# A change to a kernel

A Trainium2 kernel in raw Bass. Each change is traced through the code before it is run; then its result is given, and at the end why.

## The inputs

From the reference program:

~~~python
kernel_name = 'mk_hybrid_d2_jaxref_r8_87a45f'
~~~

The reference program's inputs, by name, type and shape:

~~~text
L0_attn_a_x: float32 [4, 1024, 128]
L0_attn_a_ln_g: float32 [128]
L0_attn_a_ln_b: float32 [128]
L0_attn_a_w_qkv: float32 [128, 384]
L0_attn_a_b_qkv: float32 [384]
L0_attn_a_w_rel: float32 [8, 16]
L0_attn_a_w_out: float32 [128, 128]
L0_attn_a_b_out: float32 [128]
L0_attn_b_rms_w: float32 [128]
L0_attn_b_in_W: float32 [128, 512]
L0_attn_b_in_b: float32 [512]
L0_attn_b_conv_w: float32 [256, 4]
L0_attn_b_conv_b: float32 [256]
L0_attn_b_A_log: float32 [256, 16]
L0_attn_b_dbc_W: float32 [256, 48]
L0_attn_b_dbc_b: float32 [48]
L0_attn_b_dup_W: float32 [16, 256]
L0_attn_b_dup_b: float32 [256]
L0_attn_b_out_W: float32 [256, 128]
L0_attn_b_out_b: float32 [128]
L0_ffn_router_w: float32 [8, 128]
L0_ffn_w13: float32 [8, 128, 512]
L0_ffn_w2: float32 [8, 256, 128]
L1_attn_a_Wq: float32 [128, 128]
L1_attn_a_bq: float32 [128]
L1_attn_a_Wk: float32 [128, 128]
L1_attn_a_bk: float32 [128]
L1_attn_a_Wv: float32 [128, 128]
L1_attn_a_bv: float32 [128]
L1_attn_a_Wg: float32 [128, 3]
L1_attn_a_bg: float32 [3]
L1_attn_a_Wo: float32 [128, 128]
L1_attn_a_bo: float32 [128]
L1_attn_b_q_proj_w: float32 [128, 128]
L1_attn_b_k_proj_w: float32 [128, 128]
L1_attn_b_v_proj_w: float32 [128, 128]
L1_attn_b_b_proj_w: float32 [4, 128]
L1_attn_b_q_conv_w: float32 [128, 4]
L1_attn_b_k_conv_w: float32 [128, 4]
L1_attn_b_v_conv_w: float32 [128, 4]
L1_attn_b_fir_w3: float32 [128, 3]
L1_attn_b_fir_w7: float32 [128, 7]
L1_attn_b_fir_w15: float32 [128, 15]
L1_attn_b_fir_w31: float32 [128, 31]
L1_attn_b_gate_w1: float32 [256, 152]
L1_attn_b_gate_b1: float32 [256]
L1_attn_b_gate_w2: float32 [24, 256]
L1_attn_b_gate_b2: float32 [24]
L1_attn_b_gate_log_temp: float32 [4]
L1_attn_b_alpha_stat: float32 [6]
L1_attn_b_o_norm_w: float32 [32]
L1_attn_b_o_proj_w: float32 [128, 128]
L1_ffn_w1_w: float32 [512, 128]
L1_ffn_w1_s: float32 [512]
L1_ffn_w2_w: float32 [512, 128]
L1_ffn_w2_s: float32 [512]
L1_ffn_h1_w: float32 [512, 512]
L1_ffn_h1_s: float32 [512]
L1_ffn_h2_w: float32 [512, 512]
L1_ffn_h2_s: float32 [512]
L1_ffn_w3_w: float32 [128, 512]
L1_ffn_w3_s: float32 [128]
~~~

## The kernel

This version passes the check below. Parts that the changes do not touch are left out, as marked.

~~~python
from collections import Counter, defaultdict
from contextlib import ExitStack
import itertools
import math
import numpy as np
import concourse.bass as bass
from concourse import mybir
F32 = mybir.dt.float32
BF16 = mybir.dt.bfloat16
F16 = mybir.dt.float16
U32 = mybir.dt.uint32
ALU = mybir.AluOpType
ACT = mybir.ActivationFunctionType
AX_X = mybir.AxisListType.X
P = 128
B, T, D = 4, 1024, 128
TILES = B * T // P
TPB = T // P
BANK = 512
CHUNKS = B * T // BANK
TPC = BANK // P
HALVES = T // BANK
# ... lines 23 to 27 left out
    def one(self):
        self.sent += 1
        return self.sem, 1
    def dma(self):
        self.sent += 16
        return self.sem, 16
    def at(self, n):
        return self.sem, self.base + n
# ... lines 36 to 42 left out
        made = []
# ... lines 44 to 54 left out
    made = 0
# ... lines 56 to 77 left out
        self.slots, self.n, self.over = slots, 0, Counter()
        self.before = [None] * len(slots)
    def take(self, by):
        at = self.n % len(self.slots)
        self.n += 1
        self.over[by] += 1
        earlier, self.before[at] = self.before[at], (by, self.over[by])
# ... lines 85 to 87 left out
        self.slot, self.n, self.earlier, self.over = slot, n, earlier, over
def wait_empty(pe, use, empty):
    if use.earlier:
        by, count = use.earlier
        pe.wait_ge(*empty[by].at(count))
class Banks:
    def __init__(self):
        self.n, self.before = Counter(), {}
# ... lines 96 to 106 left out
        for piece, after in zip(chain, chain[1:]):
            then[piece].append(after)
    for piece, needed in needs.items():
# ... lines 110 to 144 left out
        for begin, which, piece, part in ready:
# ... lines 146 to 155 left out
        _, which, begin, piece, part, filled = min(possible)
# ... lines 157 to 160 left out
        for one in names.split():
# ... lines 162 to 171 left out
        if frees(piece) in taken:
# ... lines 173 to 176 left out
def product_of_halves(pe, out, left, right, first=True, last=True):
    pairs = ((left[0], right[0]), (left[0], right[1]), (left[1], right[0]))
    for i, (a, b) in enumerate(pairs):
        made = pe.matmul(out, a, b, start=first and i == 0, stop=last and i == 2)
    return made
def banks(psum, n, first=0):
    return [psum[:, i, :] for i in range(first, first + n)]
class Norm:
    def __init__(self, net, sbuf, ring, xn, xT, second_eps=None, twice=None, gain=None, shift=None, held=TILES,
                 known=False):
        self.known = int(known)
        self.net, self.ring, self.xn, self.xT = net, ring, xn, xT
        self.second_eps, self.twice, self.gain, self.shift, self.held = second_eps, twice, gain, shift, held
# ... lines 190 to 201 left out
        for half in range(HALVES):
# ... lines 203 to 321 left out
HEADS = 16
# ... lines 323 to 326 left out
GROUP = 4
GROUPS = HEADS // GROUP
# ... lines 329 to 339 left out
        def sbuf(what, shape, dtype=F32):
            return stack.enter_context(nc.sbuf_tensor("attn_" + what, shape, dtype))
# ... lines 342 to 345 left out
        SLOTS = 2
# ... lines 347 to 357 left out
        gain = sbuf("gain", [P, 2])
# ... lines 359 to 362 left out
        ones = sbuf("ones", [1, P])
# ... lines 364 to 367 left out
        xT = sbuf("xT", [P, B * T])
# ... lines 369 to 379 left out
        mixed = sbuf("mixed", [P, 2, BANK])
# ... lines 381 to 385 left out
        xn = weights[:].rearrange("p a h (t d) -> p (a h t) d", d=P)
        norm = Norm(net, sbuf, (), xn, xT, gain=gain[:, 0:1], shift=gain[:, 1:2])
# ... lines 388 to 399 left out
        key_empty, score_empty = {"act": key_act}, {"dve": score_dve, "pe": warmed}
# ... lines 401 to 426 left out
                    yield "assemble", b + 1, 0
            if at == 2 and b + 1 < B and n in (2, 6, 10):
                yield "assemble", b + 1, 1 + n // 4
# ... lines 430 to 443 left out
                    yield "assemble", 0, g
# ... lines 445 to 491 left out
        key_ring, uses = Ring(banks(ps, 3, 4)), {}
        for piece in schedule():
# ... lines 494 to 501 left out
        one = lambda *piece: uses[piece][-1]
# ... lines 503 to 843 left out
EXPERTS, HIDDEN_E = 8, 256
EB = HIDDEN_E // P
def moe_stage(nc, net, name):
    with ExitStack() as stack:
        def sbuf(what, shape, dtype=F32):
            return stack.enter_context(nc.sbuf_tensor(f"{name}_{what}", shape, dtype))
        xn = sbuf("xn", [P, TILES, P])
        xT = sbuf("xT", [P, B * T])
# ... lines 852 to 868 left out
        ps = stack.enter_context(nc.psum_tensor(f"{name}_ps", [P, 8, BANK], F32))
        norm = Norm(net, sbuf, (), xn, xT)
# ... lines 871 to 926 left out
        uses = {}
        for piece in schedule():
# ... lines 929 to 1119 left out
RMS_EPS = 1e-6
# ... lines 1121 to 1139 left out
        chains.append([(what, b) for what in ("moments", "norm_root", "rescale", "apply", "features")])
# ... lines 1141 to 1144 left out
        first = "" if b else "first_"
        chains.append([piece for m in range(CB) for piece in
                       [("softplus", b, m), (first + "delta", b, m)]
                       + [(what, b, m, k) for k in range(2) for what in ("part", first + "rest")]])
# ... lines 1149 to 1178 left out
    for what in ("rates", "decay", "inputs", "scan", "product"):
# ... lines 1180 to 1203 left out
        return None if piece[0] in MAMBA_FILLED_BY.values() else (MAMBA_FILLED_BY.get(piece[0], piece[0]),) + piece[1:]
    return planned(chains, needs, MAMBA_COST, 0.008, {}, MAMBA_TABLE, banks_for, frees)
def mamba_stage(nc, net, known):
    with ExitStack() as stack_of:
        def sbuf(what, shape, dtype=F32):
            return stack_of.enter_context(nc.sbuf_tensor("mamba_" + what, shape, dtype))
        given = {}
        def load(what, shape, dtype=F32):
# ... lines 1212 to 1217 left out
        gain = load("gain", [P, 1])
# ... lines 1219 to 1231 left out
        xT = sbuf("xT", [P, T])
# ... lines 1233 to 1243 left out
        xn = sbuf("xn", [P, TPB, P])
        twice = sbuf("twice", [P, TPB, P])
# ... lines 1246 to 1253 stand in the diff
            "early_loaded loaded begun rates_made act_step dve_step pool_step steps_full steps_act steps_dve first_tapped x1_made "
            "raised logged first_delta first_times first_rested delta_made times_made copied rested "
# ... lines 1256 to 1276 left out
        for piece in order["pe"]:
# ... lines 1278 to 1283 left out
        with nc.Block() as block:
# ... lines 1285 to 1301 left out
                def wait_empty(use):
                    for key, count in use.earlier:
                        pe.wait_ge(*emptied[key].at(count))
# ... lines 1305 to 1378 left out
            def _(act):
# ... lines 1380 to 1415 left out
                def bc(b, i, half):
                    use = steps["bc", b, i, half]
                    _, into, bias, rows = into_of[i]
# ... lines 1419 to 1570 left out
BLOCK, PICKED = 32, 8
BLOCKS = T // BLOCK
# ... lines 1573 to 1575 left out
def sparse_stage(nc, net, known):
    with ExitStack() as stack:
        def sbuf(what, shape, dtype=F32):
            return stack.enter_context(nc.sbuf_tensor("sparse_" + what, shape, dtype))
        def internal(what, shape, dtype=F32):
            return nc.dram_tensor("sp_" + what, shape, dtype, kind="Internal").ap()
        dram = net.dram
        scale = HD ** -0.5
        SLOTS, PEAKS, PIECE = 2, 4, BANK // HD
        scratch = internal("halves", (B, 2, 2, P, T), F16)
        table_k = [internal("table_k%d" % b, (HEADS * BLOCKS, 2 * HD * BLOCK), F16) for b in range(B)]
# ... lines 1587 to 1593 stand in the diff
        gates_dram = internal("gates", (3, B * T))
        given = []
        def load(name, shape, dtype=F32, source=None):
            buffer = sbuf(name, shape, dtype)
            given.append((buffer, dram["s_" + name] if source is None else source))
# ... lines 1599 to 1607 left out
        block_sum = load("block_sum", [P, 32])
# ... lines 1609 to 1622 left out
        xT = sbuf("xT", [P, B * T])
# ... lines 1624 to 1629 left out
        means = sbuf("means", [P, 2, BLOCKS])
        mean_rows = sbuf("mean_rows", [P, 2, HEADS * BLOCKS])
        mean_rows_v = sbuf("mean_rows_v", [P, HEADS * BLOCKS])
        mean_values = sbuf("mean_values", [P, 2, GROUPS, 32])
# ... lines 1634 to 1640 stand in the diff
        score_rows = sbuf("score_rows", [GROUPS, GROUP, BLOCKS])
# ... lines 1642 to 1644 left out
        ones = sbuf("ones", [GROUPS, 1])
# ... lines 1646 to 1652 left out
        under = sbuf("under", [P, HALVES, 3, PIECE])
        gate_rows = sbuf("gate_rows", [P, HALVES, 3, PIECE])
        mixed = sbuf("mixed", [P, HALVES, BANK])
        xn = weights[:].rearrange("p a h (t d) -> p (a h t) d", d=P)
# ... lines 1657 to 1674 stand in the diff
        fill_in = net.signals("fill_in0 fill_in1")
# ... lines 1676 to 1681 left out
        key_empty = {"act": key_act, "dve": key_dve}
        score_empty = {"dve": score_dve}
        columns = lambda half: slice(half * BANK, (half + 1) * BANK)
# ... lines 1685 to 1688 left out
        PER_GROUP = 8
# ... lines 1690 to 1702 stand in the diff
                yield "v", b + 1, 0
# ... lines 1704 to 1750 stand in the diff
            yield None
            yield "split", b
        def among(work, *others):
            work, done = list(work), [0 for _ in others]
            others = [list(other) for other in others]
            for i, piece in enumerate(work):
                yield piece
                for n, other in enumerate(others):
                    while done[n] < (i + 1) * len(other) // len(work):
# ... lines 1760 to 1773 stand in the diff
                yield "assemble_picked", b + 1
# ... lines 1775 to 1793 left out
        places = {(0, 4): 12, (0, 6): 13, (1, 0): 14}
        def schedule():
# ... lines 1796 to 1804 left out
            for i in range(4):
                yield "qk", 0, i
# ... lines 1807 to 1809 left out
                yield "store", 0, n
# ... lines 1811 to 1834 stand in the diff
            def next_score():
                if scores:
                    _, g, half, unit = scores.pop(0)
                    yield "score", g, half, unit
# ... lines 1839 to 1842 left out
                        yield "turn_peaks", *waiting.pop()
# ... lines 1844 to 1850 stand in the diff
                for n in range(PER_GROUP):
# ... lines 1852 to 1885 left out
        key_ring, uses = Ring(banks(ps, 3, 4)), {}
# ... lines 1887 to 1893 stand in the diff
                 "numerators": (key_ring, "act", 2), "project": (score_ring, "dve", 1)}
        for piece in schedule():
# ... lines 1896 to 1898 left out
        one = lambda *piece: uses[piece][-1]
        with nc.Block() as block:
            @block.sync
            def _(sp):
                for n, (buffer, source) in enumerate(given):
                    sp.dma_start(buffer[:], source).then_inc(*(early_loads if n < early else loads).dma())
# ... lines 1905 to 1916 left out
                def table(b):
                    into = table_k[b].rearrange("(k h) (d s t) -> s (h d) k t", h=HEADS, s=2, d=HD)
# ... lines 1919 to 1924 left out
                def assemble(b, n):
                    if b < SLOTS:
                        return
                    slot, into = b % SLOTS, (q_stack, k_stack)[n]
                    sp.wait_ge(*key_full.at(one("exp", GROUPS * (b - SLOTS + 1) - 1, 1, 3, GROUP - 1).n))
                    sp.wait_ge(*stored[n].at(16 * (b + 1)))
                    for i, sides in enumerate(HALF_TERMS):
                        for h in range(GROUP):
# ... lines 1933 to 1959 stand in the diff
                    sp.dma_start(picked_v[b].rearrange("j (h d) t -> h j (d t)", d=HD),
                                 gathered_v[:]).then_inc(*picked_out.dma())
                def choose(b):
                    sp.wait_ge(*picked_out.at(32 * (b + 1)))
                    if b:
                        sp.wait_ge(*key_full.at(one("split", b - 1).n))
                    sp.dma_start(chosen_v[:].rearrange("p (j t) -> p j t", t=BLOCK),
                                 picked_v[b].rearrange("j p t -> p j t")).then_inc(*chosen_in.dma())
                def assemble_picked(b):
# ... lines 1969 to 1985 left out
                def below(b, half):
# ... lines 1987 to 1989 left out
                    for kind in range(2):
                        for h in range(GROUP):
                            at = 32 * h + HD
                            sp.dma_start(below_dram[b, half, kind, :, h, :].unsqueeze(0),
# ... lines 1994 to 2000 stand in the diff
                    sp.dma_start(under[:, half, 0, :], block_inverse[b, half].rearrange(
                        "h (c t) -> (h c) t", t=PIECE)).then_inc(*under_in[half].dma())
                    for k in range(3):
                        sp.dma_start(gate_rows[:, half, k, :], gates_dram[k, tokens(b, half)].rearrange(
                            "(c t) -> c t", t=PIECE).unsqueeze(0).broadcast_to(
                            [HEADS, HD, PIECE])).then_inc(*under_in[half].dma())
                def under_rows(b, half):
# ... lines 2008 to 2011 left out
                    sp.dma_start(under[:, half, 1:3, :], below_dram[b, half].rearrange(
                        "a g h (c t) -> (g h c) a t", t=PIECE)).then_inc(*under_in[half].dma())
# ... lines 2014 to 2018 left out
                def spread(b, half):
                    no = HALVES * b + half
                    sp.wait_ge(*factor_out.at(16 * (no + 1)))
                    if no:
# ... lines 2023 to 2034 stand in the diff
                    if piece in pieces:
                        pieces[piece](*at)
            @block.gpsimd
            def _(pool):
# ... lines 2039 to 2046 left out
                def qk(b, i):
# ... lines 2048 to 2057 left out
                def assemble(b, n):
# ... lines 2059 to 2066 left out
                def fetch(b):
# ... lines 2068 to 2094 left out
            def _(pe):
# ... lines 2096 to 2107 left out
                def qk(b, i):
# ... lines 2109 to 2120 left out
                def lay(b, c):
# ... lines 2122 to 2143 left out
                def block_turn(b, half):
# ... lines 2145 to 2151 left out
                def block_power(b, half, g):
                    use = one("block_power", b, half, g)
                    pe.wait_ge(*key_act.at(one("block_turn", b, half).over))
                    wait_empty(pe, use, key_empty)
                    pe.matmul(use.slot, mean_rows[:, b % 2, tile(g)], q_value[:, b % 2, columns(half)],
                              start=True, stop=False)
# ... lines 2158 to 2175 stand in the diff
                def locate(b):
                    use = one("locate", b)
                    pe.wait_ge(*ranked.at(b + 1))
                    wait_empty(pe, use, key_empty)
                    pe.matmul(use.slot[:, 0:1], top_apart[:].rearrange("g h c j -> g (h c j)"), ones[:],
                              start=True, stop=True).then_inc(*key_full.one())
                def warm(n, *step):
# ... lines 2183 to 2187 left out
                def lay_scores(b):
                    use = one("lay_scores", b)
                    pe.wait_ge(*scored.at(b + 1))
                    wait_empty(pe, use, key_empty)
                    pe.transpose(use.slot[0:GROUPS, 0:P], block_score[:], net.ident[:]).then_inc(*key_full.one())
                def split(b):
# ... lines 2194 to 2228 left out
                def score(g, half, unit):
# ... lines 2230 to 2243 left out
                def pair_of_heads(g, half, s, pair):
# ... lines 2245 to 2266 left out
                    def mask_keys(use):
                        begin = 0 if first else 1
# ... lines 2269 to 2289 left out
                def weigh(g, half, s):
                    b, head, kind = g // GROUPS, GROUP * (g % GROUPS), s // 2
# ... lines 2292 to 2321 left out
                def project(b, half):
# ... lines 2323 to 2325 left out
                    for j in range(TPC):
                        made = pe.matmul(use.slot[:, 0, tile(j)], mixed[:, half, tile(j)], w_out[:],
                                         start=True, stop=True)
# ... lines 2329 to 2336 stand in the diff
                for piece, *at in schedule():
                    if piece in pieces:
                        pieces[piece](*at)
            @block.scalar
            def _(act):
# ... lines 2342 to 2352 left out
                def qk(b, i):
# ... lines 2354 to 2374 left out
                def lay(b, c):
# ... lines 2376 to 2387 left out
                def block_turn(b, half):
                    use = one("block_turn", b, half)
                    act.wait_ge(*key_full.at(use.n))
                    act.copy(block_peak_rows[:, columns(half)], use.slot[0:2 * HEADS, :]).then_inc(*key_act.one())
                def block_power(b, half, g):
                    use = one("block_power", b, half, g)
                    if b >= 2:
                        act.wait_ge(*key_dve.at(one("block_score", b - 2, half, GROUPS - 1).over))
# ... lines 2396 to 2407 stand in the diff
                    act.copy(p_values[:, b, :, :, 0:HD], use.slot[:, 0:SELECTED].rearrange(
                        "p (j h d) -> p j h d", j=SELECTED // P, h=HEADS)).then_inc(*key_act.one())
                def turn_peaks(g, half):
# ... lines 2411 to 2414 left out
                    act.copy(peak_rows[:, at % PEAKS, :], use.slot[0:4 * GROUP, :]).then_inc(*key_act.one())
                def exp(g, half, s, h):
                    use, at = one("exp", g, half, s, h), step_no(g, half, s)
                    begin = P if s == 2 and half == 0 else 0
# ... lines 2419 to 2457 left out
            def _(dve):
                settle = Settled(dve, step)
                norm.begin(dve)
                def normalise_input(b):
                    norm.apply(dve, b)
                    if b == 0:
# ... lines 2464 to 2470 stand in the diff
                        dve.wait_ge(*early_loads.at(16 * early))
                        dve.tensor_scalar(b_qkv[:, 0:1], b_qkv[:, 0:1], scale, None, ALU.mult).then_inc(*begun.one())
# ... lines 2473 to 2490 left out
                def block_peaks(b, i):
                    use = one("block_peak", b, i)
                    dve.wait_ge(*score_full.at(use.n))
                    dve.tensor_reduce(block_peak[:, 2 * i:2 * i + 2, :], use.slot.rearrange(
                        "p j (h k) -> p j h k", k=BLOCKS), AX_X, ALU.max).then_inc(*score_dve.one())
                def block_parts(b):
                    dve.wait_ge(*score_dve.at(one("block_peak", b, 3).over))
                    if b:
                        dve.wait_ge(*key_full.at(one("block_turn", b - 1, 1).n))
                    settle(dve.tensor_scalar(block_peak_parts[:, :, :, 0], block_peak[:], -1.0, None, ALU.mult))
# ... lines 2501 to 2509 stand in the diff
                        dve.wait_ge(*key_full.at(one("block_out", b, half).n))
                    if b and half == g == 0:
                        dve.wait_ge(*scored.at(b))
                    here = powers[:, b % 2, half, g, :]
                    dve.wait_ge(*key_full.at(use.n))
# ... lines 2515 to 2525 stand in the diff
                def rank(b):
                    dve.wait_ge(*key_dve.at(one("lay_scores", b).over))
# ... lines 2528 to 2533 left out
                    if b:
                        dve.wait_ge(*key_full.at(one("locate", b - 1).n))
# ... lines 2536 to 2538 left out
                def locate(b):
# ... lines 2540 to 2545 left out
                def score(g, half, unit):
# ... lines 2547 to 2570 left out
                def project(b, half):
                    use = one("project", b, half)
                    first = b * TPB + half * TPC
                    x = net.residual[:, first:first + TPC, :].rearrange("p t d -> p (t d)")
                    dve.wait_ge(*biased.at(b + 1))
                    dve.wait_ge(*score_full.at(use.n))
# ... lines 2577 to 2583 stand in the diff
                    if piece in pieces:
# ... lines 2585 to 2587 left out
WB = WIDE // P
def ffn_stage(nc, net, name, stored=None):
    with ExitStack() as stack:
        def sbuf(what, shape, dtype=F32):
            return stack.enter_context(nc.sbuf_tensor(f"{name}_{what}", shape, dtype))
        xn = sbuf("xn", [P, TILES, P])
# ... lines 2594 to 2597 left out
        ps = stack.enter_context(nc.psum_tensor(f"{name}_ps", [P, 8, BANK], F32))
        norm = Norm(net, sbuf, (), xn, None)
# ... lines 2600 to 2645 left out
        ring, uses, splits, ended = Ring(banks(ps, 8)), {}, 0, {}
        first_split = {}
        for piece in schedule():
# ... lines 2649 to 2661 left out
        for piece in schedule():
# ... lines 2663 to 2862 left out
KH, KD, KC = 4, 32, 32
# ... lines 2864 to 2953 left out
        for _, _, k, half in scaled:
# ... lines 2955 to 2963 left out
    for no, (b, half) in enumerate(halves):
        before = halves[no - 1] if no else None
        first = ("stat", b, half, 0)
# ... lines 2967 to 2996 left out
        if piece[0] in ("cross", "keep"):
# ... lines 2998 to 3011 left out
def delta_stage(nc, net, known):
    with ExitStack() as stack:
        def sbuf(what, shape, dtype=F32):
            return stack.enter_context(nc.sbuf_tensor("delta_" + what, shape, dtype))
# ... lines 3016 to 3025 left out
        eye = load("eye", [P, KC])
# ... lines 3027 to 3037 left out
        xT = sbuf("xT", [P, B * T])
# ... lines 3039 to 3060 left out
        late = sbuf("late", [P, BANK])
# ... lines 3062 to 3071 left out
        xn = branch[:, 0:4, :].rearrange("p a (t d) -> p (a t) d", d=P)
        norm = Norm(net, sbuf, (), xn, xT, known=known)
# ... lines 3074 to 3083 left out
        columns = lambda half: slice(half * BANK, (half + 1) * BANK)
# ... lines 3085 to 3098 left out
        for piece in order["dve"]:
# ... lines 3100 to 3103 left out
        psum, uses, crosses = Banks(), {}, {}
        all_heads = ps[:, 0:CPT, 0:8 * KC].rearrange("p a (m t n) -> p a m t n", m=2, t=2)
        for piece in order["pe"]:
# ... lines 3107 to 3122 left out
        one = lambda *piece: uses[piece][-1]
# ... lines 3124 to 3170 left out
                def wait_empty(use):
                    for key, count in use.earlier:
                        pe.wait_ge(*emptied[key].at(count))
# ... lines 3174 to 3720 left out
def build_network(nc, dram, stages=STAGES):
    net = Net(nc, dram)
    with ExitStack() as stack:
        def load(name, shape):
            return stack.enter_context(nc.sbuf_tensor("w_" + name, shape, F32))
        net.residual = stack.enter_context(nc.sbuf_tensor("residual", [P, TILES, P], F32))
        net.ident = load("ident", [P, P])
        net.expert_rank = load("expert_rank", [P, EXPERTS])
        net.router = load("router", [P, EXPERTS])
        net.norm_buffers = [load("ln_" + name, shape) for name, shape in (
            ("stats", [P, TILES, 6]), ("moments", [P, TILES, 2]), ("std", [P, TILES]), ("inv", [P, TILES]), ("eps", [P, 2]))]
        net.first_in, net.rest_in = net.signals("first_in rest_in")
# ... lines 3733 to 3764 left out
def layouts(given):
    def flipped(name):
        return np.ascontiguousarray(np.asarray(given[name]).T)
    def columns(name, n=P):
        return np.ascontiguousarray(np.asarray(given[name]).reshape(-1, n).T)
# ... lines 3770 to 3837 left out
def constants():
# ... lines 3839 to 3848 left out
    bf, half = mybir.dt.np(BF16), mybir.dt.np(F16)
# ... lines 3850 to 3852 left out
    select = np.zeros((P, 2, 32), f)
    for h in range(GROUP):
        for d in range(HD):
            select[32 * h + d, 0, HD * h + d] = 1
# ... lines 3857 to 3868 stand in the diff
    own_tile = np.where(i[None, :] <= i[:, None], 0.0, MASKED)
    before = np.where(i[None, :] > i[:, None], 0.0, MASKED)
    c["s_mask_q"] = np.stack([np.full((P, P), MASKED), own_tile, before, own_tile], 1).astype(bf)
    c["s_mask_k"] = np.stack([before.T, own_tile.T, before.T, own_tile.T], 1).astype(bf)
# ... lines 3873 to 3913 left out
~~~

## The check

Each version is built for the chip and then run in the instruction-level simulator with its race detector on. The run must end, and the outputs must be finite and agree with the reference within bounds. A version can fail by a data race, a semaphore race, a deadlock, NaN or inf, wrong values, a read of memory that it has not written, or a refusal by the build. The simulator fills memory that was never written with NaN and refuses most reads of bytes that still belong to an earlier tile.

## Change 1, to the kernel above

~~~diff
--- before.py
+++ after.py
@@ -1246,8 +1246,8 @@
         ps = stack_of.enter_context(nc.psum_tensor("mamba_ps", [P, 8, BANK], F32))
         pair = lambda i: ps[:, i:i + 2, :].rearrange("p a t -> p (a t)")
         summed = pair(6)
-        norm = Norm(net, sbuf, (), xn, xT, RMS_EPS, twice, gain[:, 0:1], held=TPB)
-        x = net.residual[:].rearrange("p t d -> p (t d)", known=known)
+        norm = Norm(net, sbuf, (), xn, xT, RMS_EPS, twice, gain[:, 0:1], held=TPB, known=known)
+        x = net.residual[:].rearrange("p t d -> p (t d)")
         (early_loaded, loaded, begun, rates_made, act_step, dve_step, pool_step, steps_full, steps_act, steps_dve, first_tapped, x1_made,
          raised, logged, first_delta, first_times, first_rested, delta_made, times_made, copied, rested,
          drive_made, scanned, product_made, gathered, gated, biased) = net.signals(
@@ -1587,7 +1587,6 @@
         table_v = [internal("table_v%d" % b, (HEADS * BLOCKS, HD * BLOCK)) for b in range(B)]
         picked_k = internal("picked_k", (B, HEADS * PICKED, 2 * HD * BLOCK), F16)
         picked_v = internal("picked_v", (B, PICKED, HEADS * HD, BLOCK))
-        block_below = internal("block_below", (B, HALVES, GROUPS, GROUP, BANK))
         block_inverse = internal("block_inverse", (B, HALVES, HEADS, BANK))
         below_dram = internal("below", (B, HALVES, 2, GROUPS, GROUP, BANK))
         factor_dram = internal("factor", (B, HALVES, 3, HEADS, BANK))
@@ -1634,7 +1633,6 @@
         block_peak = sbuf("block_peak", [P, TPB, HEADS])
         block_peak_parts = sbuf("block_peak_parts", [P, TPB, HEADS, 2], F16)
         block_peak_rows = sbuf("block_peak_rows", [2 * HEADS, T], F16)
-        block_under = sbuf("block_under", [P, HALVES, PIECE])
         factor = sbuf("factor", [P, 3, BANK])
         block_sums = sbuf("block_sums", [P, HALVES, GROUPS])
         block_score = sbuf("block_score", [P, GROUPS])
@@ -1657,18 +1655,17 @@
         gates = weights[:].rearrange("p a h q -> p (a h q)")[0:3, :]
         powers = sums[:].rearrange("p a g (h q) -> p a h g q", h=HALVES)
         compressed = xT[:].rearrange("p (b t) -> p b t", b=B)
-        block_rows = mixed
         block_inverse_rows = factor[:, 0:HALVES, :]
         numerators = q_value[:].rearrange("p h (a q) -> p h a q", a=2)
         ps = stack.enter_context(nc.psum_tensor("sparse_ps", [P, 8, BANK], F32))
         out_acc = ps[:, 7, :]
         norm = Norm(net, sbuf, (), xn, xT, known=known)
         (early_loads, loads, begun, key_full, key_act, key_dve, score_full, score_dve, halved, means_made, gates_out, biased,
-         block_parts_made, block_below_out, block_below_in, block_inverted, block_inverse_out, block_inverse_in,
+         block_parts_made, block_inverse_out,
          scored, ranked, picked_out, chosen_in, table_in, peaks_made, weighed, summed,
          below_out, last_below_out, inverted, factor_out, factor_in, blended, mixed_made, step, pool_step) = net.signals(
             "early_loads loads begun key_full key_act key_dve score_full score_dve halved means_made gates_out biased "
-            "block_parts_made block_below_out block_below_in block_inverted block_inverse_out block_inverse_in "
+            "block_parts_made block_inverse_out "
             "scored ranked picked_out chosen_in table_in peaks_made weighed summed "
             "below_out last_below_out inverted factor_out factor_in blended mixed_made step pool_step")
         (gather_in,) = net.signals("gather_in", unused=True)
@@ -1690,13 +1687,25 @@
         step_no = lambda g, half, s: PER_GROUP * g + 4 * half + s
         sum_no = lambda g, half, kind: 2 * (HALVES * g + half) + kind + 1
         turn_no = lambda g, half: HALVES * g + half
-        def attend_blocks(b):
-            nxt = b + 1 < B
+        def begin_blocks(b):
             for i in range(4):
                 yield "block_peak", b, i
+            yield "block_parts", b
+            yield "mean_turn", b
+            for half in range(HALVES):
+                yield "block_turn", b, half
+        def attend_blocks(b):
+            nxt, scored, picked = b + 1 < B, b >= 1, b >= 2
+            if scored:
+                yield "block_keep", b - 1
+            for g in range(GROUPS):
+                yield "block_power", b, 0, g
                 if nxt:
-                    yield "qk", b + 1, i
-            yield "block_parts", b
+                    yield "qk", b + 1, g
+                if scored:
+                    yield "block_score", b - 1, 0, g
+            if picked:
+                yield "keep_picked", b - 2
             if nxt:
                 for n in range(2):
                     yield "store", b + 1, n
@@ -1704,47 +1713,60 @@
                 yield "v", b + 1, 1
                 yield "table", b + 1
                 yield "means", b + 1
-            for half in range(HALVES):
-                yield "block_turn", b, half
-            if nxt:
-                yield "lay", b + 1, 0
-                yield "lay", b + 1, 1
-            for g in range(GROUPS):
-                yield "block_power", b, 0, g
-            if nxt:
-                yield "mean_turn", b + 1
+            if picked:
+                yield "choose", b - 2
+                if b - 2 < SLOTS:
+                    yield "assemble_picked", b - 2
+            if 1 <= b <= SLOTS:
+                yield "assemble", b - 1, 0
             for g in range(GROUPS):
                 yield "block_power", b, 1, g
-            for half in range(HALVES):
-                yield "block_out", b, half
-        def score_blocks(b):
-            yield "block_below", b, 0
-            yield "block_below", b, 1
-            yield None
-            yield None
-            yield "block_under", b
-            yield None
-            yield None
-            yield "block_invert", b
-            yield "block_keep", b
-            yield "block_inverse_rows", b
-            yield None
-            yield None
-            yield None
+                if nxt and g < 2:
+                    yield "lay", b + 1, g
+            if scored:
+                for g in range(GROUPS):
+                    yield "block_score", b - 1, 1, g
+                yield "sum_scores", b - 1
+            if nxt:
+                yield "block_peak", b + 1, 0
+            if scored:
+                yield "lay_scores", b - 1
+            if nxt:
+                yield "block_peak", b + 1, 1
+            if scored:
+                yield "rank", b - 1
+            yield "block_invert", b, 0
+            yield "block_out", b, 0
+            if nxt:
+                yield "block_peak", b + 1, 2
+                yield "block_peak", b + 1, 3
+            yield "block_out", b, 1
+            if scored:
+                yield "locate", b - 1
+                yield "fetch", b - 1
+            if 1 <= b <= SLOTS:
+                yield "assemble", b - 1, 1
+            if nxt:
+                yield from list(begin_blocks(b + 1))[4:]
+            yield "block_invert", b, 1
+            if picked:
+                yield "split", b - 2
+        def score_last_blocks(b):
             for half in range(HALVES):
                 for g in range(GROUPS):
-                    yield "block_score", b, half, g
-            yield "lay_scores", b
-            yield "rank", b
-            yield "locate", b
-            yield "fetch", b
+                    yield [("block_score", b, half, g)]
+            yield [("sum_scores", b), ("lay_scores", b)]
+            yield [("rank", b)]
+            yield [("locate", b)]
+            yield [("fetch", b)]
+            yield [("keep_picked", b)]
+            yield [("choose", b)]
+            yield [("split", b)]
         def pick_blocks(b):
             yield None
             yield None
             yield "keep_picked", b
             yield "choose", b
-            if b < SLOTS:
-                yield "assemble_picked", b
             yield None
             yield None
             yield None
@@ -1760,14 +1782,14 @@
                         if other[done[n]]:
                             yield other[done[n]]
                         done[n] += 1
-        late = list(score_blocks(B - 1))
-        late, later = late[:-12], late[-12:] + [piece for piece in pick_blocks(B - 1) if piece]
+        later = list(score_last_blocks(B - 1))
         def between(g, n):
             b, at = g // GROUPS, g % GROUPS
             if g == 0 and n < 3:
-                yield from later[4 * n:4 * (n + 1)]
+                for pieces in later[4 * n:4 * (n + 1)]:
+                    yield from pieces
             if (g, n) in places:
-                yield later[places[g, n]]
+                yield from later[places[g, n]]
             if at == 1 and b + 1 < B and b + 1 >= SLOTS and n in (3, 6):
                 yield "assemble", b + 1, n // 6
             if at == 2 and b + 1 < B and b + 1 >= SLOTS and n == 3:
@@ -1811,24 +1833,18 @@
             yield "table", 0
             yield from norm_pieces(1)
             yield "means", 0
-            yield "mean_turn", 0
             yield "lay", 0, 0
             yield "lay", 0, 1
+            begin = list(begin_blocks(0))
             for b in range(2, B):
                 yield "moments", b
                 yield from norm_pieces(b)
+                yield from begin[4 * (b - 2):4 * (b - 1)]
             for c in range(CHUNKS):
                 yield "gate", c
             yield ("keep_gates",)
             for b in range(B):
-                others = [[("warm", 4)] * 8]
-                if b >= 1:
-                    others.append(score_blocks(b - 1))
-                if b >= 2:
-                    others.append(pick_blocks(b - 2))
-                if 1 <= b <= SLOTS:
-                    others.append([("assemble", b - 1, n) for n in range(2)])
-                yield from among(attend_blocks(b), *others)
+                yield from attend_blocks(b)
             scores = [("score", g, half, unit) for g in range(total) for half in range(HALVES)
                       for unit in range(units)]
             waiting = []
@@ -1844,7 +1860,7 @@
                 elif waiting:
                     yield "turn_peaks", *waiting.pop()
             first = [piece for _ in range(units + lead) for piece in (*next_score(), ("warm", 2))]
-            yield from among(first, late, pick_blocks(B - 2))
+            yield from among(first, [("block_keep", B - 1)], pick_blocks(B - 2))
             yield "warm", 10
             pending = None
             for g in range(total):
@@ -1887,7 +1903,7 @@
         takes = {"turn": (key_ring, "act", 2), "gate": (key_ring, "act", 1), "qk": (key_ring, "act", 1),
                  "v": (key_ring, "act", 1), "lay": (key_ring, "act", 1), "mean_turn": (key_ring, "act", 1),
                  "block_peak": (score_ring, "dve", 1), "block_turn": (key_ring, "act", 1),
-                 "block_power": (key_ring, "act", 1), "block_out": (key_ring, "act", 2),
+                 "block_power": (key_ring, "act", 1), "block_out": (key_ring, "act", 1), "block_invert": (key_ring, "dve", 1),
                  "block_score": (key_ring, "dve", 1), "lay_scores": (key_ring, "dve", 1),
                  "locate": (key_ring, "dve", 1), "split": (key_ring, "act", 1), "score": (score_ring, "dve", 1),
                  "turn_peaks": (key_ring, "act", 1), "exp": (key_ring, "act", 1),
@@ -1933,27 +1949,11 @@
                             at = 32 * h + HD * i
                             sp.dma_start(into[at:at + HD, slot], scratch[b, n, sides[n]].rearrange(
                                 "(c h d) t -> h d c t", h=GROUP, d=HD)[h]).then_inc(*stack_in[slot].dma())
-                def block_below_out_of(b, half):
-                    sp.wait_ge(*key_act.at(one("block_out", b, half).over))
+                def block_keep(b):
+                    sp.wait_ge(*key_dve.at(one("block_invert", b, HALVES - 1).over))
                     for g in range(GROUPS):
-                        sp.dma_start(block_below[b, half, g], block_rows[32 * g:32 * g + GROUP, half, :]).then_inc(
-                            *block_below_out.dma())
-                def block_under_in(b):
-                    sp.wait_ge(*block_below_out.at(16 * HALVES * GROUPS * (b + 1)))
-                    if b:
-                        sp.wait_ge(*block_inverse_out.at(16 * b))
-                    sp.dma_start(block_under[:], block_below[b].rearrange(
-                        "a g h (c t) -> (g h c) a t", t=PIECE)).then_inc(*block_below_in.dma())
-                def block_keep(b):
-                    sp.wait_ge(*block_inverted.at(b + 1))
-                    sp.dma_start(block_inverse[b].rearrange("a h (c t) -> (h c) a t", t=PIECE),
-                                 block_under[:]).then_inc(*block_inverse_out.dma())
-                def block_rows_in(b):
-                    sp.wait_ge(*block_inverse_out.at(16 * (b + 1)))
-                    if b:
-                        sp.wait_ge(*key_full.at(one("block_score", b - 1, HALVES - 1, GROUPS - 1).n))
-                    sp.dma_start(block_inverse_rows[0:HEADS], block_inverse[b].rearrange(
-                        "a h t -> h a t")).then_inc(*block_inverse_in.dma())
+                        sp.dma_start(block_inverse[b, :, GROUP * g:GROUP * (g + 1), :].rearrange("a h t -> h a t"),
+                                     block_inverse_rows[32 * g:32 * g + GROUP]).then_inc(*block_inverse_out.dma())
                 def keep_picked(b):
                     sp.wait_ge(*gather_in.at(32 * (b + 1)))
                     sp.dma_start(picked_k[b], gathered_k[:]).then_inc(*picked_out.dma())
@@ -1994,7 +1994,7 @@
                                          sums[at:at + 1, kind, :, columns(half)]).then_inc(*below_out.dma())
                 def gates_in(b, half):
                     no = HALVES * b + half
-                    sp.wait_ge(*block_inverse_out.at(16 * (b + 1)))
+                    sp.wait_ge(*block_inverse_out.at(16 * GROUPS * (b + 1)))
                     sp.wait_ge(*gates_out.at(16))
                     if b:
                         sp.wait_ge(*factor_out.at(16 * (no - 1)))
@@ -2023,12 +2023,12 @@
                         sp.wait_ge(*mixed_made.at(no))
                     else:
                         sp.wait_ge(*key_full.at(one("block_score", B - 1, HALVES - 1, GROUPS - 1).n))
+                        sp.wait_ge(*block_inverse_out.at(16 * GROUPS * B))
                     for k in range(3):
                         sp.dma_start(factor[:, k, :], factor_dram[b, half, k].unsqueeze(1).broadcast_to(
                             [HEADS, HD, BANK])).then_inc(*factor_in.dma())
                 pieces = {"fill": fill, "keep_gates": keep_gates, "store": store, "table": table, "assemble": assemble,
-                          "block_below": block_below_out_of, "block_under": block_under_in, "block_keep": block_keep,
-                          "block_inverse_rows": block_rows_in, "keep_picked": keep_picked, "choose": choose,
+                          "block_keep": block_keep, "keep_picked": keep_picked, "choose": choose,
                           "assemble_picked": assemble_picked, "turn_peaks": show_peaks, "below": below,
                           "gates_in": gates_in, "under": under_rows, "keep": keep, "spread": spread}
                 for piece, *at in schedule():
@@ -2158,18 +2158,25 @@
                     pe.matmul(use.slot, peak_spread[:, g, :], block_peak_rows[:, columns(half)], start=False,
                               stop=True).then_inc(*key_full.one())
                 def block_output(b, half):
+                    use = one("block_out", b, half)
                     pe.wait_ge(*key_act.at(one("block_power", b, half, GROUPS - 1).over))
                     pe.wait_ge(*key_act.at(one("mean_turn", b).over))
-                    for what, use in enumerate(uses["block_out", b, half]):
-                        wait_empty(pe, use, key_empty)
-                        for g in range(GROUPS):
-                            made = pe.matmul(use.slot[32 * g:32 * (g + 1), :],
-                                             block_sum[:] if what else mean_values[:, b % 2, g, :],
-                                             powers[:, b % 2, half, g, :], start=True, stop=True)
-                        made.then_inc(*key_full.one())
+                    wait_empty(pe, use, key_empty)
+                    for g in range(GROUPS):
+                        made = pe.matmul(use.slot[32 * g:32 * (g + 1), :], mean_values[:, b % 2, g, :],
+                                         powers[:, b % 2, half, g, :], start=True, stop=True)
+                    made.then_inc(*key_full.one())
+                def block_invert(b, half):
+                    use = one("block_invert", b, half)
+                    pe.wait_ge(*key_act.at(one("block_power", b, half, GROUPS - 1).over))
+                    wait_empty(pe, use, key_empty)
+                    for g in range(GROUPS):
+                        made = pe.matmul(use.slot[32 * g:32 * (g + 1), :], block_sum[:], powers[:, b % 2, half, g, :],
+                                         start=True, stop=True)
+                    made.then_inc(*key_full.one())
                 def score_of_blocks(b, half, g):
                     use = one("block_score", b, half, g)
-                    pe.wait_ge(*block_inverse_in.at(16 * (b + 1)))
+                    pe.wait_ge(*key_dve.at(one("block_invert", b, half).over))
                     wait_empty(pe, use, key_empty)
                     pe.matmul(use.slot, head_spread[:, g, :], block_inverse_rows[:, half, :],
                               start=True, stop=True).then_inc(*key_full.one())
@@ -2329,8 +2336,8 @@
                     made.then_inc(*score_full.one())
                 pieces = {"turn": turn, "gate": gate, "qk": qk, "v": v, "lay": lay, "mean_turn": block_means,
                           "block_peak": block_peaks, "block_turn": block_turn, "block_power": block_power,
-                          "block_out": block_output, "block_score": score_of_blocks, "lay_scores": lay_scores,
-                          "locate": locate, "warm": warm, "split": split, "score": score,
+                          "block_out": block_output, "block_invert": block_invert, "block_score": score_of_blocks,
+                          "lay_scores": lay_scores, "locate": locate, "warm": warm, "split": split, "score": score,
                           "turn_peaks": turn_peaks, "pair": pair_of_heads, "weigh": weigh, "numerators": make_numerators,
                           "project": project}
                 pe.wait_ge(*begun.at(1))
@@ -2396,12 +2403,9 @@
                     act.wait_ge(*key_full.at(use.n))
                     act.activation(powers[:, b % 2, half, g, :], use.slot, ACT.Exp).then_inc(*key_act.one())
                 def block_output(b, half):
-                    into = compressed[:, b, columns(half)], block_rows[:, half, :]
-                    if b:
-                        act.wait_ge(*block_below_out.at(16 * GROUPS * HALVES * b))
-                    for buffer, use in zip(into, uses["block_out", b, half]):
-                        act.wait_ge(*key_full.at(use.n))
-                        act.copy(buffer, use.slot).then_inc(*key_act.one())
+                    use = one("block_out", b, half)
+                    act.wait_ge(*key_full.at(use.n))
+                    act.copy(compressed[:, b, columns(half)], use.slot).then_inc(*key_act.one())
                 def split(b):
                     use = one("split", b)
                     act.wait_ge(*key_full.at(use.n))
@@ -2464,7 +2468,6 @@
                         dve.tensor_copy(ident_bf[:], net.ident[:])
                         dve.tensor_copy(ident_half[:], net.ident[:])
                         dve.memset(ones[:], 1.0)
-                        dve.memset(block_inverse_rows, 0.0)
                         dve.memset(values[:, :, :, :, HD], 1.0)
                         dve.memset(p_values[:, :, :, :, HD], 1.0)
                         dve.memset(out_acc, 0.0).then_inc(*begun.one())
@@ -2501,9 +2504,13 @@
                     dve.scalar_tensor_tensor(block_peak_parts[:, :, :, 1], block_peak[:], -1.0,
                                              block_peak_parts[:, :, :, 0], ALU.mult,
                                              ALU.subtract).then_inc(*block_parts_made.one())
-                def block_invert(b):
-                    dve.wait_ge(*block_below_in.at(16 * (b + 1)))
-                    dve.reciprocal(block_under[:], block_under[:]).then_inc(*block_inverted.one())
+                def block_invert(b, half):
+                    use = one("block_invert", b, half)
+                    if b:
+                        dve.wait_ge(*key_full.at(one("block_score", b - 1, HALVES - 1, GROUPS - 1).n))
+                        dve.wait_ge(*block_inverse_out.at(16 * GROUPS * b))
+                    dve.wait_ge(*key_full.at(use.n))
+                    dve.reciprocal(block_inverse_rows[:, half, :], use.slot).then_inc(*key_dve.one())
                 def score_of_blocks(b, half, g):
                     use, last = one("block_score", b, half, g), (half, g) == (HALVES - 1, GROUPS - 1)
                     if g == 0:
@@ -2515,11 +2522,12 @@
                     made = dve.scalar_tensor_tensor(here, here, 1.0, use.slot, ALU.mult, ALU.mult,
                                                     accum_out=block_sums[:, half, g:g + 1])
                     made.then_inc(*key_dve.one())
-                def lay_scores(b):
-                    use = one("lay_scores", b)
+                def sum_scores(b):
                     dve.wait_ge(*key_dve.at(one("block_score", b, HALVES - 1, GROUPS - 1).over))
                     dve.tensor_tensor(block_score[:], block_sums[:, 0, :], block_sums[:, 1, :],
                                       ALU.add).then_inc(*scored.one())
+                def lay_scores(b):
+                    use = one("lay_scores", b)
                     dve.wait_ge(*key_full.at(use.n))
                     dve.tensor_copy(score_rows[:].rearrange("g h k -> g (h k)"),
                                     use.slot[0:GROUPS, 0:P]).then_inc(*key_dve.one())
@@ -2577,7 +2585,7 @@
                     dve.tensor_tensor(x, use.slot[:, 0, :], x, ALU.add).then_inc(*score_dve.one())
                 pieces = {"moments": lambda b: norm.take_moments(dve, b) if b >= norm.known else None, "norm": normalise_input,
                           "means": block_means, "block_peak": block_peaks, "block_parts": block_parts,
-                          "block_invert": block_invert, "block_score": score_of_blocks, "lay_scores": lay_scores,
+                          "block_invert": block_invert, "block_score": score_of_blocks, "lay_scores": lay_scores, "sum_scores": sum_scores,
                           "rank": rank, "locate": locate, "score": score, "invert": invert, "blend": blend,
                           "project": project}
                 for piece, *at in schedule():
@@ -3857,12 +3865,15 @@
             select[32 * h + HD, 1, HD * h + d] = 1
     c["head_select"] = select
     c["s_own"] = np.repeat(np.eye(HEADS, dtype=f), HD, 0)
-    c["s_block_sum"] = np.kron(np.eye(GROUP, 32), np.ones((BLOCKS, 1))).astype(f)
+    c["s_block_sum"] = np.kron(np.tile(np.eye(GROUP), (1, 32 // GROUP)), np.ones((BLOCKS, 1))).astype(f)
     spread_peaks = np.zeros((2 * HEADS, GROUPS, P), f)
     for h in range(HEADS):
         spread_peaks[2 * h:2 * h + 2, h // GROUP, 32 * (h % GROUP):32 * (h % GROUP + 1)] = 1
     c["s_peak_spread"] = spread_peaks.astype(half)
-    c["s_head_spread"] = np.kron(np.eye(P, HEADS).reshape(P, GROUPS, GROUP), np.ones(BLOCKS)).astype(f)
+    row_of_head = np.zeros((P, HEADS), f)
+    for head in range(HEADS):
+        row_of_head[32 * (head // GROUP) + head % GROUP, head] = 1
+    c["s_head_spread"] = np.kron(row_of_head.reshape(P, GROUPS, GROUP), np.ones(BLOCKS)).astype(f)
     head = GROUP * (np.arange(P) // PICKED % GROUPS) + np.arange(P) // 32
     c["s_row_step"] = np.stack([np.full(P, HEADS), head], 1).astype(f)
     i = np.arange(P)
~~~

### Trace

1. Hunks in order.
 - Mamba: `known=known` moves from `rearrange` to `Norm`.
 - Sparse names: DRAM `block_below`, SBUF `block_under`, alias `block_rows = mixed` and four signals go.
 - Schedule: `begin_blocks`, a new `attend_blocks`, `score_last_blocks`; `among` with warms goes from the block phase; `between` reads lists.
 - `takes`: `block_out` 2 to 1 slot, `block_invert` one `key_ring` slot freed by "dve".
 - SP: `block_keep` becomes four DMAs; `gates_in` and `spread` waits change.
 - PE: `block_out` is split into `block_out` and `block_invert`; block score waits on `key_dve`.
 - ACT: one copy. DVE: no memset of `block_inverse_rows`, reciprocal from PSUM, `sum_scores` split off.
 - Constants: `s_block_sum`, `s_head_spread`.

2. Mamba. `Norm.__init__` declares `known=False` and stores `int(known)`; the sparse and delta stages pass the same keyword. The use of it in mamba is left out. The `rearrange` pattern names only p, t, d, so losing the extra keyword changes no shape. Whether batch 0's moments exist beforehand lies in unprinted lines; nothing printed contradicts it.

3. Names. The signal tuple reads `block_parts_made, block_inverse_out,` and the string holds the same two in the same order. Every printed user of the removed names is deleted too, among them `block_below_out_of`, `block_under_in`, `block_rows_in`, and the ACT wait on `block_below_out`. In `attend_blocks` the local `scored` shadows the signal only inside that generator. The DVE table gains `sum_scores`; PE has no such entry, and its loop has `if piece in pieces`.

4. Constants. `np.tile(np.eye(4), (1, 8))` is 4x32; the kron with ones(32,1) gives 128x32, matching `load("block_sum", [P, 32])`. Output row 32g+j is the sum over head 4g + j%4. All 32 columns are used, so four matmuls fill all 128 PSUM rows with true sums. `row_of_head[32*(head//4)+head%4, head]` selects row 32g+h; reshaped to 128x4x4 and kroned with ones(32) it is 128x4x128. Row and weight agree. Are unwritten rows read now that the memset is gone? `dve.reciprocal(block_inverse_rows[:, half, :], use.slot)` writes all 128 partitions of each half before the score matmul, and the replicated rows hold the same inverses as the used ones, so zero weights multiply ordinary values. Closed by that line.

5. Legality. VectorE may read fp32 PSUM and write SBUF; there is one tensor input. Four matmuls with start=True go to rows 32g of one bank. The Trainium skill's PSUM page limits `first_mm` clearing to the written quadrants, so they do not clear each other; they are column tiles, which may share a bank. The slot is 512 fp32, one bank.

6. Counts. `Ring.take` numbers `n` and `over` in schedule order. PE increments `key_full` once per `block_out` and once per `block_invert`; ACT frees one, DVE one. This matches the counts of 1 in `takes`. The single `.then_inc(*key_dve.one())` in each of `block_invert`, `block_score` and `lay_scores` follows the same schedule, so numbering agrees; `sum_scores` uses `scored` instead. `block_inverse_out`: four DMAs of 16 per b, so 64(b+1). DVE waits 64b, `gates_in` 64(b+1), `spread` 256 for the first. All full totals, never partial.

7. First trips. `begin_blocks(0)` has 8 pieces; b=2 takes [0:4], b=3 takes [4:8]: block_peak x4, then parts, mean_turn, two block_turns. `means` 0 precedes them. `attend_blocks(0)`: powers, qk 1, stores, v, table, means 1, powers half 1 with lay, invert(0,0), outs, peaks 1, begin_blocks(1)[4:], invert(0,1). Could a constant used by `block_peak` or `block_turn` be awaited only in `gate`, which now comes later for batch 0? Their PE lines, and the waits on `loads`, are left out; this stays an unprinted point.

8. Middle trip, b=2. `block_keep` 1 waits for invert(1,1), which ended trip 1. Block scores 1, half 0: PE waits invert(1,0). `keep_picked` 0 waits gather 32, fetched in trip 1. `choose` 0, `assemble_picked` 0. sum_scores 1, lay_scores 1, rank 1. invert(2,0) on DVE waits block_score(1,1,3) on PE and 128 on `block_inverse_out`, both earlier pieces. fetch 1 follows keep_picked 0. split 0 follows choose 0. Every printed wait points to an earlier piece and all engines walk one order, so no cycle is seen. Slot release by invert(2,0) depends only on those earlier pieces too.

9. `factor` hazards. Does DVE overwrite `block_inverse_rows` while PE or the DMA still reads? `dve.wait_ge(*key_full.at(one("block_score", b - 1, HALVES - 1, GROUPS - 1).n))` covers both halves of PE reads, and `block_inverse_out.at(16 * GROUPS * b)` covers the DMA. SP reads after `key_dve` of half 1, and the VectorE queue is strict FIFO on the Trainium skill's PSUM page, with the count including half 0. `spread` waits both before reusing `factor`. Closed.

10. `powers`. DVE scales `here` in place. PE reads half h in `block_out` and `block_invert`. DVE waits `block_out(b, half).n`, and the score product itself waits for the inverse of that half, hence for the invert matmuls. ACT's rewrite for b waits block_score(b-2). Closed.

11. Other shared buffers. `block_peak_rows`: ACT's block_turn(b+1) is gated by a PE result issued after every block_power(b), and matmuls complete in order. `block_peak_parts` waits on block_turn b-1, already earlier. `block_score`: sum_scores b follows DVE's lay_scores b-1, which awaited the transpose that read it. `block_sums`: guarded by `scored.at(b)`. `mean_values` is by b%2; mean_turn b+1 follows block_out b. `compressed` overwrites batch b of xT, after its qk, v and the gates. `q_value`: qk b+1 writes the other parity, whose block_power b-1 was already consumed by ACT.

12. Last trip. `score_last_blocks` has 8+7 = 15 entries; `between` takes [0:4], [4:8], [8:12], and `places` 12, 13, 14 are keep_picked, choose, split. lay_scores is paired with sum_scores in entry 8, so the indices hold. `pick_blocks(2)` drops `assemble_picked` only for b < 2, which trips 2 and 3 issue. `block_keep` 3 goes at the end of `first`, before `gates_in` needs 256 for b=3; for b=0 it needs only 64. The DMA shapes are both [4, 2, 512].

13. Weighing. No printed line leads to a fault. The riskiest access is the DVE reciprocal into `block_inverse_rows` while block-score matmuls and the keep DMA read it; the two waits at the top of DVE's `block_invert` close it. The remaining doubt is over unprinted load waits after the reordering of batch 0 and mamba's use of `known`. A pass is forecast.

Verdict before the run: it passes the check (chance of passing: 83 in 100).

### Result

The version passed the check. It also gave the right result on a Trainium2 chip.

## Why change 1 passed

A near version produced NaN or inf:

~~~text
NonfiniteError: sparse_factor has 57344 nonfinite elements, 87.5%
~~~

From that version to this one:

~~~diff
--- before.py
+++ after.py
@@ -3866,10 +3866,13 @@
     c["head_select"] = select
     c["s_own"] = np.repeat(np.eye(HEADS, dtype=f), HD, 0)
-    c["s_block_sum"] = np.kron(np.eye(GROUP, 32), np.ones((BLOCKS, 1))).astype(f)
+    c["s_block_sum"] = np.kron(np.tile(np.eye(GROUP), (1, 32 // GROUP)), np.ones((BLOCKS, 1))).astype(f)
     spread_peaks = np.zeros((2 * HEADS, GROUPS, P), f)
     for h in range(HEADS):
         spread_peaks[2 * h:2 * h + 2, h // GROUP, 32 * (h % GROUP):32 * (h % GROUP + 1)] = 1
     c["s_peak_spread"] = spread_peaks.astype(half)
-    c["s_head_spread"] = np.kron(np.eye(P, HEADS).reshape(P, GROUPS, GROUP), np.ones(BLOCKS)).astype(f)
+    row_of_head = np.zeros((P, HEADS), f)
+    for head in range(HEADS):
+        row_of_head[32 * (head // GROUP) + head % GROUP, head] = 1
+    c["s_head_spread"] = np.kron(row_of_head.reshape(P, GROUPS, GROUP), np.ones(BLOCKS)).astype(f)
     head = GROUP * (np.arange(P) // PICKED % GROUPS) + np.arange(P) // 32
     c["s_row_step"] = np.stack([np.full(P, HEADS), head], 1).astype(f)
~~~

The risk lies in what now fills `block_inverse_rows`. The memset is gone, and `dve.reciprocal(block_inverse_rows[:, half, :], use.slot)` inverts all 128 rows of a bank, although only 4 heads in each group of 32 rows are kept.

The constants hold it. `np.tile(np.eye(GROUP), (1, 32 // GROUP))` makes 32 columns with no zero column, so every row is a sum of exponentials. The spare rows repeat the used inverses.

The near version kept `np.eye(GROUP, 32)`, whose columns 4 to 31 are zero. Then 28 of every 32 rows sum to 0 and the reciprocal is infinite. That is 4 × 28 × 512 = 57344 of 128 × 512 = 65536 elements, 87.5%, exactly the message. The check fails a version by NaN or inf, and the message here names the on-chip buffer `sparse_factor`, not an output.

`row_of_head[32 * (head // GROUP) + head % GROUP, head] = 1` is the companion. The old `np.eye(P, HEADS)` reads head h at row h, where the new layout holds head h % 4, so heads 4 to 15 would get another head's inverse; that fault alone is not run.

The reuse of `factor` by the next batch is ordered by DVE's waits on the last `block_score` and on `block_inverse_out.at(16 * GROUPS * b)`; its first reuse by `spread` is ordered by the same two kinds of wait on SP.

The trace in hindsight. The forecast was right. Step 4 decided it: it built both constants and found no zero row for the reciprocal, which the near run confirms.

Step 7 is false in its order "invert(0,0), outs, peaks 1": `block_peak` (1,0) and (1,1) come before `block_invert` (0,0), and (1,2) and (1,3) stand between the two `block_out` pieces. No conclusion rests on it.

Steps 2 and 7 left open mamba's use of `known` and the load waits for the earlier batch 0. Step 11 rested on unprinted waits for `q_value`. The simulator pass and the correct chip result settle these for this program.

To carry over. When a change takes a reciprocal over all rows of a matmul's output and drops the memset, check that the stationary constant has no zero column, and that the constant reading the result selects the rows of the new layout.
